# A change to a kernel

A Trainium2 kernel in raw Bass. Each change is traced through the code before it is run; then its result is given, and at the end why.

## The inputs

The reference program's inputs, by name, type and shape:

~~~text
x: float32 [3125, 160]
src: int32 [100000]
dst: int32 [100000]
edge_attr_3: float32 [100000, 3]
edge_attr_4: float32 [100000, 4]
edge_attr_64: float32 [100000, 64]
edge_attr_8: float32 [100000, 8]
node_vec1: float32 [3125, 1]
L0_gnn_Wsc0: float32 [64, 64]
L0_gnn_Wsc1: float32 [32, 32]
L0_gnn_Wl1_0: float32 [64, 64]
L0_gnn_Wl1_1: float32 [32, 32]
L0_gnn_Wfc1: float32 [8, 64]
L0_gnn_Wfc2: float32 [64, 64]
L0_gnn_Wfc3: float32 [64, 192]
L0_gnn_Wl2_s: float32 [96, 64]
L0_gnn_Wl2_v: float32 [96, 32]
L0_gnn_Wa: float32 [96, 1]
L1_gnn_W_skip0: float32 [64, 96]
L1_gnn_W_skip1: float32 [32, 32]
L1_gnn_W_nl0: float32 [64, 64]
L1_gnn_W_nl1: float32 [32, 32]
L1_gnn_W_fc1: float32 [64, 64]
L1_gnn_W_fc2: float32 [64, 224]
L1_gnn_W_out_s: float32 [96, 96]
L1_gnn_W_out_v: float32 [128, 32]
~~~

## The kernel

This version passes the check below. Parts that the changes do not touch are left out, as marked.

~~~python
from contextlib import ExitStack
import concourse.bass as bass
from concourse import mybir
from concourse.alu_op_type import AluOpType as ALU
F32 = mybir.dt.float32
I32 = mybir.dt.int32
ACT = mybir.ActivationFunctionType
AX = mybir.AxisListType
N, E = 3125, 100000
FT = 5
P = 128
NT = -(-N // P)
NP = NT * P
NC = NT // FT
assert NT % FT == 0
S, V = 64, 32
D = S + 3 * V
G = 4
NGRP = -(-E // (P * G))
NGRP += NGRP % 2
TILES = NGRP * G
EP = TILES * P
GE = G * P
WIN = 24
W8 = 8
SWEEP = -(-(N + 1) // W8)
ACCW = max(NP, N + WIN, SWEEP * W8 + WIN)
FEAT = 320
NTAB = 4
ZROWS = -(-(N + P) // (NGRP // 2))
TROWS = NGRP // 2 * ZROWS
OW = 96 + 96
GW = S + 5 * V
# ... lines 34 to 40 stand in the diff
RP = 112
RT = TILES // RP
assert RP * RT == TILES
NPAIR = TILES // 2
AHEAD = 3 * FT + 1
RING5 = 4
EPS = 1e-5
def since(eng, sem, count):
    if not isinstance(count, int) or count > 0:
        eng.wait_ge(sem, count)
# ... lines 51 to 55 left out
    first = min(-(-first // unroll) * unroll, total)
# ... lines 57 to 65 left out
def idle_matmuls(pe, bank, square, count, times=4):
    for _ in range(count):
        pe.matmul(bank, square, square.unsqueeze(1).to_broadcast([P, times, P]), start=True, stop=True)
# ... lines 69 to 72 left out
def gnn_kernel(nc, t, out):
    top = ExitStack()
    with top:
        def sb(ctx, name, shape, dt=F32):
            return ctx.enter_context(nc.sbuf_tensor(name, shape, dt))
        def pb(ctx, name, shape, dt=F32):
            return ctx.enter_context(nc.psum_tensor(name, shape, dt))
        def sem(ctx, name):
            return ctx.enter_context(nc.semaphore(name))
        src_f = sb(top, "src_f", [P, TILES])
        rel_f = sb(top, "rel_f", [P, TILES])
        dst_f = sb(top, "dst_f", [P, TILES])
        src_i = sb(top, "src_i", [P, TILES], I32)
        pad_off = sb(top, "pad_off", [P, TILES])
        base_i = sb(top, "base_i", [P, NGRP], I32)
        tile_i = sb(top, "tile_i", [P, TILES], I32)
        slot_f = sb(top, "slot_f", [P, NGRP])
        slot_rel = sb(top, "slot_rel", [P, NGRP])
        lane_f = sb(top, "lane_f", [P, 1])
        pos4 = sb(top, "pos4", [P, 4, WIN])
# ... lines 93 to 95 left out
        f1 = sb(top, "f1", [P, NT, D])
        xres = sb(top, "xres", [P, NT, D])
        a_col = sb(top, "a_col", [P, NT])
        a2_col = sb(top, "a2_col", [P, NT])
        win_ok = sb(top, "win_ok", [P, 1], I32)
        mv = sb(top, "mv", [P, NT, 2])
        rstd = sb(top, "rstd", [P, NT])
        ntmp = sb(top, "ntmp", [P, 2, NT])
# ... lines 104 to 117 left out
        with ExitStack() as cs:
# ... lines 119 to 121 left out
            c1, c1p = ExitStack(), ExitStack()
            base_f = sb(c1, "base_f", [P, NGRP])
            dst_i = sb(c1, "dst_i", [P, TILES], I32)
            slot_i = sb(c1, "slot_i", [P, NGRP], I32)
            lane_i = sb(c1, "lane_i", [P, 1], I32)
            cidx_i = sb(c1, "cidx_i", [P, 1], I32)
            cidx_f = sb(c1, "cidx_f", [P, 1])
            quad = sb(c1, "quad", [P, 4])
            mask4 = sb(c1, "mask4", [P, 4])
            posw = sb(c1, "posw", [P, WIN])
            tile_f = pad_off
            ones = sb(c1, "ones", [P, P])
            ext = sb(c1, "ext", [P, 6])
            w_s = sb(c1, "w_s", [S, 2, S])
            w_v = sb(c1, "w_v", [96, 2, 96])
            w_s2 = sb(c1, "w_s2", [S, 2, S])
            w_v2 = sb(c1, "w_v2", [96, 2, 96])
            xt = sb(c1, "xt", [P, 2, NP])
            xt_s, xt_v = xt[0:S, 0, :], xt[0:96, 1, :]
            dirs = xt[0:RP, 0, 0:RT * 3 * P].rearrange("p (a c e) -> p a c e", a=RT, c=3)
# ... lines 142 to 156 stand in the diff
            zeroed, dv, rdv, win_set, src_set = (sem(cs, n) for n in ("zeroed", "dv", "rdv", "win_set", "src_set"))
            dsq_done, droot_done = sem(cs, "dsq_done"), sem(cs, "droot_done")
            c2 = ExitStack()
            w1 = sb(c2, "w1", [16, P])
            w2 = sb(c2, "w2", [P, P])
            w3 = sb(c2, "w3", [P, 192])
# ... lines 163 to 167 left out
            gat = sb(c2, "gat", [P, 4, G, D])
            pos = sb(c2, "pos", [P, WIN])
            ohot = sb(c2, "ohot", [P, G, W8])
            sel = sb(c2, "sel", [P, 2, G, W8, 4])
            place = sb(c2, "place", [P, 2, 4, WIN])
# ... lines 173 to 176 left out
            ps_h1w, ps_h2w = (pb(c2, n, [P, 512]) for n in ("ps_h1", "ps_h2"))
            ps_h1, ps_h2 = ps_h1w[:, 0:256], ps_h2w[:, 0:256]
            ps_w = [pb(c2, f"ps_w{i}", [P, G, 256]) for i in range(2)]
            ps_p = pb(c2, "ps_p", [P, 512])
            ps_gw = pb(c2, "ps_g", [P, 2, 256])
# ... lines 182 to 198 left out
            bst = sb(c3, "bst", [P, NT, 6])
# ... lines 200 to 205 left out
            alpha = sb(c3, "alpha", [P, NT])
# ... lines 207 to 211 left out
            ps_r = [pb(c3, f"ps_r{i}", [P, 512]) for i in range(3)]
            ps_x = [pb(c3, f"ps_x{i}", [P, 4, P]) for i in range(2)]
# ... lines 214 to 246 left out
            gacc = sb(c4, "gacc", [P, D])
            gtmp = sb(c4, "gtmp", [P, 4, V])
            gfeat = sb(c4, "gfeat", [P, 3, P])
            ps_x4 = pb(c4, "ps_x4", [P, G, 512])
            ps_w4 = pb(c4, "ps_w4", [P, 2, 512])
            ps_o = pb(c4, "ps_o", [P, 2, 256])
            ps_d = pb(c4, "ps_d", [P, 2, 256])
# ... lines 254 to 267 left out
            upd = sb(c4, "upd", [P, 2, FT, D])
            bst5 = sb(c4, "bst5", [P, NT, 6])
            shift = sb(c4, "shift", [P, NT])
            orow = f1
            ps_so = [ps_x4[:, 2 * i:2 * i + 2, 0:FT * 96].rearrange("p h (a f) -> p h a f", a=FT) for i in range(2)]
            tin_a, tin_b = ([sem(cs, f"tin_{n}{i}") for i in range(NC)] for n in "ab")
# ... lines 274 to 281 left out
            def _(sp):
                def load_hot(g, r):
                    since(sp, hot4_done, g - 1)
                    sp.dma_start(dst_bc[:, r, :], t["hot_dst"][bass.ds(g, 1), :, :].squeeze(0)).then_inc(hot_in[r], 16)
                    sp.dma_start(dir_bc[:, r, :], t["hot_dir"][bass.ds(g, 1), :, :].squeeze(0)).then_inc(hot_in[r], 16)
                def load_edges(g, r):
                    sp.dma_start(ea64[:, r, :], t["ea64"][bass.ds(g, 1), :, :].squeeze(0)).then_inc(ea_in[r], 16)
                def load_src(g, r):
                    since(sp, same_done, g - 1)
# ... lines 291 to 316 stand in the diff
                    sp.dma_start(w2[S * h:S * h + S, S * h:S * h + S], t["L0_gnn_Wfc2"]).then_inc(w_in, 16)
                    sp.dma_start(w3raw[S * h:S * h + S, :], t["L0_gnn_Wfc3"]).then_inc(w_in, 16)
                sp.dma_start(y[:, :, :], t["ea4"]).then_inc(y_in, 16)
                def load_ea8(u, r):
# ... lines 321 to 327 stand in the diff
                    sp.wait_ge(dirs_ready, 1)
                    for a in range(RT):
                        sp.dma_start(sh_rows[:, a, 1:4, :], dirs[:, a, :, :]).then_inc(sh_out, 16)
                def spread_dirs(j):
                    sp.dma_start(t["hot_dir"][bass.ds(j * 2, 2), :, :].rearrange("g (k n c) e -> (g k) n (c e)", k=G, c=4),
                                 t["sh_rows"][bass.ds(j * 2 * G, 2 * G), :, :].rearrange("k c e -> k (c e)").unsqueeze(1)
                                 .to_broadcast([2 * G, W8, 4 * P])).then_inc(hot_out, 16)
                def load(u, j, r):
# ... lines 336 to 341 left out
                    if r == 0:
# ... lines 343 to 345 left out
                        sp.dma_start(t["hot_dst"][two, :, :].rearrange("g (k n) e -> (g k) n e", k=G),
                                     t["dst_rows"][two, :, :].rearrange("g k e -> (g k) e").unsqueeze(1)
                                     .to_broadcast([2 * G, 32, P])).then_inc(hot_out, 16)
# ... lines 349 to 366 left out
                for c in range(3):
                    q = slice(V * c, V * c + V)
# ... lines 369 to 377 left out
                for c in range(3):
                    q = slice(V * c, V * c + V)
# ... lines 380 to 382 left out
                for h in range(2):
                    q = slice(S * h, S * h + S)
                    sp.dma_start(wf1[q, q], t["L1_gnn_W_fc1"]).then_inc(w_in4, 16)
                    for c, at, lo, n in WF2_PARTS:
                        sp.dma_start(wf2[q, c, at:at + n], t["L1_gnn_W_fc2"][:, lo:lo + n]).then_inc(w_in4, 16)
# ... lines 388 to 394 left out
                for u in range(NT):
                    m, at = divmod(u, FT)
                    if u == AHEAD:
                        sp.wait_ge(r_ready, NT)
# ... lines 399 to 407 left out
                sp.wait_ge(y_out[0], 16 * (-(-NC // 2)))
                sp.wait_ge(y_out[1], 16 * (NC // 2))
                for r in range(3):
                    sp.wait_ge(feat_out[r], 16 * len(range(r, NT, 3)))
# ... lines 412 to 452 left out
                sp.wait_ge(o_out, 16 * NC)
            @block.gpsimd
            def _(pool):
                pool.memset(w_v[:, :, :], 0.0).then_inc(w_zero, 1)
# ... lines 457 to 460 left out
                pool.iota(lane_i[:, :], pattern=[[0, 1]], base=0, channel_multiplier=1).then_inc(lane_ok, 1)
                pool.iota(quad[:, :], pattern=[[1, 4]], base=0, channel_multiplier=0,
                          allow_small_or_imprecise_dtypes=True).then_inc(lane_ok, 1)
                pool.iota(posw[:, :], pattern=[[1, WIN]], base=P, channel_multiplier=0,
                          allow_small_or_imprecise_dtypes=True).then_inc(lane_ok, 1)
                for k in range(2):
                    pool.iota(rank_i[:, k:k + 1], pattern=[[0, 1]], base=(191 + k) << 23,
                              channel_multiplier=-(1 << 23)).then_inc(lane_ok, 1)
                pool.iota(pos[:, :], pattern=[[1, WIN]], base=0, channel_multiplier=0,
                          allow_small_or_imprecise_dtypes=True).then_inc(lane_ok, 1)
# ... lines 471 to 478 left out
                pool.wait_ge(f_out, 16 * NC)
                def gather(u, j, r):
# ... lines 481 to 485 left out
                    for k in range(G):
                        at = r % 4 * G + k
# ... lines 488 to 502 left out
                for u in range(NT):
# ... lines 504 to 508 left out
                    pool.tensor_copy(fst[:, r, 0, 96:FW].rearrange("p (c u) -> p c u", c=3)[:, :, 0:V],
                                     row[:, S:D].rearrange("p (c u) -> p c u", c=3))
                    pool.tensor_copy(fst[:, r, 1:4, 0:V], row[:, S:D].rearrange("p (c u) -> p c u", c=3))
# ... lines 512 to 522 left out
                def scatter(u, j, r):
# ... lines 524 to 527 left out
                    for k in range(2):
                        pool.indirect_dma_start(
                            out=t["tabs"][into[k]],
                            out_offset=bass.IndirectOffsetOnAxis(ap=sidx[:, r, k:k + 1], axis=0),
                            in_=summed[:, r, k, 0:OW], in_offset=None, compute_op=ALU.add,
# ... lines 533 to 539 left out
                def root5(m):
                    chunk = slice(m * FT, (m + 1) * FT)
                    first, var, scale, tmp = ntmp[:, 0, chunk], ntmp[:, 1, chunk], rstd[:, chunk], shift[:, chunk]
                    pool.wait_ge(lv5, m + 1)
                    link6(pool.tensor_tensor(first, var, a2_col[:, chunk], ALU.pow))
                    link6(pool.tensor_tensor(tmp, first, first, ALU.mult))
                    link6(pool.tensor_tensor(tmp, tmp, var, ALU.mult))
                    link6(pool.tensor_scalar(tmp, tmp, -0.5, 1.5, ALU.mult, ALU.add))
                    link6(pool.tensor_tensor(scale, first, tmp, ALU.mult))
                    link6(pool.tensor_tensor(tmp, mv[:, chunk, 0], scale, ALU.mult))
                    pool.tensor_scalar(tmp, tmp, -1.0, None, ALU.mult).then_inc(shift_done, 1)
                pool.memset(a2_col[:, :], -0.5).then_inc(half_set, 1)
                pool.wait_ge(half_set, 1)
                for m in range(NC):
                    root5(m)
            @block.scalar
            def _(act):
# ... lines 557 to 566 stand in the diff
                    act.wait_ge(n_ready, u + 1)
                    act.activation(frow[:, m, at, :], ps_n[u % 4][:, 0:D], ACT.Copy,
                                   scale=a_col[:, u:u + 1]).then_inc(f_ready, 1)
                    if at == FT - 1:
# ... lines 571 to 579 stand in the diff
                act.wait_ge(w_in, 16 * 6)
                act.activation(w3[:, :], w3raw[:, :], ACT.Copy, scale=1.0 / 8.0).then_inc(w3_ok, 1)
                def collect(u, r):
                    act.wait_ge(part_ready, u + 1)
                    since(act, agg_done, u - 1)
                    act.activation(parts[:, r % 2, :], ps_p[:, 0:FEAT], ACT.Copy).then_inc(part_done, 1)
                def gelus(u, j, r):
                    act.wait_ge(h1_ready, u + 1)
                    since(act, h2_ready, u - 1)
                    act.activation(h1[:, r % 2, :], ps_h1[:, :], ACT.Gelu_apprx_tanh,
                                   scale=8.0 ** -0.5).then_inc(g1_done, 1)
# ... lines 591 to 595 left out
                    act.activation(h2[:, r % 2, :], ps_h2[:, :], ACT.Gelu_apprx_tanh,
                                   scale=1.0 / 8.0).then_inc(g2_done, 1)
                    if r % 4 == 0 and runs(u + 4, NGRP):
                        since(act, prod_done, u - 8)
                        act.activation(gidx[:, (r // 4 + 1) % 4, :], src_i[:, bass.ds(u * G + 4 * G, 4 * G)],
                                       ACT.Copy).then_inc(gidx_done, 1)
# ... lines 602 to 611 left out
                act.activation(r_s[0:S, 0, :], r_raw[0:S, 0, 0:65], ACT.Copy, scale=inv).then_inc(r_ok, 1)
                act.activation(r_s[96:P, 1, :], r_raw[96:P, 1, 0:65], ACT.Copy, scale=inv * 3.0 ** -0.5).then_inc(r_ok, 1)
                for c in range(3):
                    act.activation(r_v[S:P, 1 + c, V * c:V * c + V], r_raw[S:P, 3, 0:V], ACT.Copy, scale=inv).then_inc(r_ok, 1)
                act.activation(r_v[0:96, 0, :], r_raw[0:96, 2, :], ACT.Copy, scale=inv).then_inc(r_ok, 1)
# ... lines 617 to 619 left out
                def out_rows(u):
                    m, at = divmod(u, FT)
                    act.wait_ge(y_ready, u + 1)
                    if at == 0 and m >= 2:
                        act.wait_ge(y_out[m % 2], 16 * (m // 2))
                    act.activation(f1[:, u, 0:D], ps_y[u % 2][:, 0:D], ACT.Copy)
                    act.activation(skrow[:, m % 2, at, :], ps_y[u % 2][:, D:D + OW], ACT.Copy).then_inc(y_done, 1)
                def root(m):
                    tiles = slice(m * FT, (m + 1) * FT)
# ... lines 629 to 631 left out
                for c, square in enumerate((nrm[:, 0, :], nrm[:, 1, :], rel_f[:, :])):
                    act.activation(square, sh[:, :, c], ACT.Square).then_inc(square_done, 1)
                root(0)
                for m in range(NC):
                    for u in range(m * FT, (m + 1) * FT):
# ... lines 637 to 639 left out
                        act.activation(xt2_v[:, u % 2, :], ps_x[u % 2][0:96, 1, :], ACT.Copy).then_inc(xt2_done, 1)
# ... lines 641 to 650 left out
                act.activation(ro_s[0:V, :], ro_raw[0:V, 0, :], ACT.Copy, scale=inv * 3.0 ** -0.5).then_inc(ro_ok, 1)
                act.activation(ro_s[V:S, :], ro_raw[V:S, 0, :], ACT.Copy, scale=inv).then_inc(ro_ok, 1)
                act.activation(ro_s[S:P, :], ro_raw[S:P, 0, :], ACT.Copy, scale=inv).then_inc(ro_ok, 1)
                for k in range(2):
                    for q in range(4):
                        cross = q == 3 or (k == 1 and q == 1)
                        act.activation(ro_v[V * q:V * q + V, k, :], ro_raw[V * q:V * q + V, 1 + k, :], ACT.Copy,
                                       scale=inv * (2.0 ** -0.5 if cross else 1.0)).then_inc(ro_ok, 1)
# ... lines 659 to 668 left out
                def step(s, j, r):
# ... lines 670 to 674 left out
                    if runs(u, NPAIR):
                        act.wait_ge(o_ready, u + 1)
                        since(act, d_ready, u - 1)
                        act.activation(msg[:, ur % 2, :, 0:96], ps_o[:, :, 0:96], ACT.Copy).then_inc(os_done, 1)
                    u, uj, ur = lagged(s, j, r, 2, 4)
                    if runs(u, NPAIR):
# ... lines 681 to 683 left out
                        act.activation(summed[:, ur, :, :], ps_d[:, :, 0:LW], ACT.Copy).then_inc(sum_done, 1)
# ... lines 685 to 690 left out
                def normalise(m):
                    act.wait_ge(shift_done, m + 1)
                    for u in range(m * FT, (m + 1) * FT):
                        act.activation(orow[:, u, :], orow[:, u, :], ACT.Identity, scale=rstd[:, u:u + 1],
                                       bias=shift[:, u:u + 1]).then_inc(on_done, 1)
                act.activation(shift[:, 0:1], rstd[:, 0:1], ACT.Sigmoid)
                for m in range(NC + 1):
                    if m < NC:
# ... lines 699 to 706 left out
            def window_sums(pe, part, at, r, ready):
                v0, v1 = 2 * S, 2 * S + 96
                for c in range(3):
                    pe.matmul(ps_g[r][V * c:V * c + V, 72:96], part[:, v0 + V * c:v0 + V * c + V], at[:, 0, :],
                              start=True, stop=True)
                for c in range(3):
                    pe.matmul(ps_g[r][96:P, 72:96], part[:, v1 + V * c:v1 + V * c + V], at[:, 1 + c, :],
                              start=c == 0, stop=c == 2)
                for h in range(2):
                    last = pe.matmul(ps_g[r][S * h:S * h + S, 0:72], part[:, S * h:S * h + S],
                                     at[:, h:h + 3, :].rearrange("p c w -> p (c w)"), start=True, stop=True)
                last.then_inc(ready, 1)
            @block.tensor
            def _(pe):
                pe.wait_ge(consts, 1)
                idle_matmuls(pe, ps_warm[:, :], ones[:, :], 5)
# ... lines 723 to 739 stand in the diff
                pe.wait_ge(f_ready, NT)
                pe.wait_ge(res_ready, NT)
                pe.wait_ge(w_in, 16 * 6)
                pe.wait_ge(w3_ok, 1)
                def layer1(u, r, j):
                    pe.wait_ge(ea8_in[r], 16 * (j + 1))
# ... lines 746 to 800 left out
                def nodes():
                    def update(u):
                        since(pe, xp_done, u - 2)
                        here = slice(u * P, u * P + P)
# ... lines 805 to 811 left out
                    def turn(u):
# ... lines 813 to 815 left out
                        pe.transpose(ps_x[u % 2][0:96, 1, :], xres[:, u, S:D], ident[:, :]).then_inc(tr_done, 1)
# ... lines 817 to 844 left out
                def second_layer(gather):
# ... lines 846 to 854 left out
                    def step(s, j, r):
# ... lines 856 to 858 left out
                        if runs(s, NPAIR):
                            pe.wait_ge(relu_done, j * 2 + r // 2 + 1)
                            since(pe, feat_done, s)
                            at = slice(P * (r % 2), P * (r % 2) + P)
# ... lines 863 to 899 left out
                def sweep_gather(g, r, turn):
                    for k in range(G):
# ... lines 902 to 904 left out
                        with pe.Fori(0, NT) as b:
                            settled(pe, goh_done, q * NT + b + 1, passed_g)
                            pe.transpose(ps_x4[:, 2, 3 * P:4 * P], goh[:, :], ident[:, :]).then_inc(gt_ready, 1)
                            settled(pe, goht_done, q * NT + b + 1, passed_g)
                            pe.matmul(ps_x4[:, 3, 0:D], goht[:, :], f1[:, bass.ds(b, 1), 0:D].squeeze(1),
# ... lines 910 to 938 left out
                for m in range(NC):
# ... lines 940 to 942 left out
                    for n, part in enumerate((tsum[:, m % 2, :, :], tabs[:, m % RING5, 2, :, :], tabs[:, m % RING5, 3, :, :])):
# ... lines 944 to 947 left out
                                             start=n == 0, stop=n == 2)
                    last.then_inc(so_ready, 1)
            @block.vector
            def _(dve):
                done = [0]
                def first(ins):
# ... lines 954 to 998 stand in the diff
                dve.wait_ge(zeroed, 2)
                dve.wait_ge(y_in, 16)
                rowed = [0]
                def linkr(ins):
                    rowed[0] += 1
                    ins.then_inc(rdv, 1)
# ... lines 1005 to 1010 left out
                def row_sums():
                    linkr(dve.tensor_tensor(dsq, dsq, dtmp, ALU.add))
                    linkr(dve.tensor_tensor(dtmp, dirs[:, :, 2, :], dirs[:, :, 2, :], ALU.mult))
                def row_last():
                    dve.tensor_tensor(dsq, dsq, dtmp, ALU.add).then_inc(dsq_done, 1)
# ... lines 1016 to 1021 left out
                def row_factor():
                    linkr(dve.tensor_scalar(dtmp, dtmp, -0.5 * 3.0 ** 0.5, 1.5 * 3.0 ** 0.5, ALU.mult, ALU.add))
                    linkr(dve.tensor_tensor(dinv, dinv, dtmp, ALU.mult))
                def row_dirs():
                    dve.tensor_tensor(dirs, dirs, dinv.unsqueeze(2).to_broadcast([RP, RT, 3, P]),
                                      ALU.mult).then_inc(dirs_ready, 1)
                def select(u, r, rel, count):
                    since(dve, sel_ready, count - 1)
                    dve.tensor_tensor(ohot[:, :, :], pos[:, 0:W8].unsqueeze(1).to_broadcast([P, G, W8]),
                                      rel.unsqueeze(2).to_broadcast([P, G, W8]), ALU.is_equal).then_inc(hot_done, 1)
                    dve.wait_ge(hot_done, count)
                    dve.tensor_tensor(sel[:, r, :, :, :], ohot[:, :, :].unsqueeze(3).to_broadcast([P, G, W8, 4]),
                                      y[:, bass.ds(u * G, G), :].unsqueeze(2).to_broadcast([P, G, W8, 4]),
                                      ALU.mult).then_inc(sel_ready, 1)
                def positions(r, slot):
                    dve.tensor_scalar(place[:, r, :, :], pos4[:, :, :], slot, None, ALU.is_equal).then_inc(place_ready, 1)
                def products(u, j, r):
# ... lines 1039 to 1041 left out
                    dve.tensor_tensor(feats[:, h, :, 0:2 * S].rearrange("p k (a s) -> p k a s", a=2),
                                      ps_w[h][:, :, 0:2 * S].rearrange("p k (a s) -> p k a s", a=2),
                                      gat[:, r, :, 0:S].unsqueeze(2).to_broadcast([P, G, 2, S]), ALU.mult)
                    gv = gat[:, r, :, S:D].rearrange("p k (c u) -> p k c u", c=3)
                    for to, at in ((2 * S, 2 * S), (2 * S + 96, 2 * S + V)):
                        last = dve.tensor_tensor(feats[:, h, :, to:to + 96].rearrange("p k (c u) -> p k c u", c=3),
                                                 ps_w[h][:, :, at:at + V].unsqueeze(2).to_broadcast([P, G, 3, V]),
                                                 gv, ALU.mult)
                    last.then_inc(prod_done, 1)
                def add_window(r, base):
                    for acc, at, n in ((acc_a, 0, 3), (acc_b, 72, 1)):
                        part = acc[:, :, bass.ds(base, WIN)]
# ... lines 1054 to 1085 left out
                def general():
                    positions(0, lane_f[:, 0:1])
                    def step(u, j, r):
# ... lines 1089 to 1100 left out
                        dve.tensor_copy(dcur[:, :], dst_f[:, bass.ds(u * G, G)]).then_inc(cur_done, 1)
                        with dve.Fori(0, SWEEP) as n:
# ... lines 1103 to 1108 left out
                            dve.tensor_scalar(dcur[:, :], dcur[:, :], float(-W8), None, ALU.add).then_inc(cur_done, 1)
                    steps(dve, NGRP, step, 12, 4)
                def nodes():
# ... lines 1112 to 1119 left out
                    def updated(u):
                        here, ps = xres[:, u, :], ps_r[u % 3]
                        dve.wait_ge(r_ready, u + 1)
                        dve.tensor_tensor(alpha[:, u:u + 1], ps[:, S:S + 1], a2_col[:, u:u + 1], ALU.mult).then_inc(al_done, 1)
# ... lines 1124 to 1126 left out
                        dve.scalar_tensor_tensor(here[:, S:D], ps[:, 65:161], alpha[:, u:u + 1], here[:, S:D],
                                                 ALU.mult, ALU.add).then_inc(xp_done, 1)
                        dve.wait_ge(xp_done, u + 1)
                        dve.bn_stats(bst[:, u, :], here).then_inc(bs_done, 1)
                    def squares():
                        dve.wait_ge(square_done, 3)
                        link(dve.tensor_tensor(nrm[:, 0, :], nrm[:, 0, :], nrm[:, 1, :], ALU.add))
                        dve.tensor_tensor(nrm[:, 0, :], nrm[:, 0, :], rel_f[:, :], ALU.add).then_inc(sq_done, 1)
# ... lines 1135 to 1146 left out
                    for m in range(NC):
# ... lines 1148 to 1155 left out
                        dve.tensor_scalar(ntmp[:, 1, tiles], mv[:, tiles, 1], EPS, None, ALU.add).then_inc(ln_var, 1)
# ... lines 1157 to 1159 left out
                        for u in chunk:
                            dve.tensor_scalar(xres[:, u, :], xres[:, u, :], mv[:, u, 0:1], rstd[:, u:u + 1],
                                              ALU.subtract, ALU.mult).then_inc(x1_done, 1)
                    parts[NC - 2]()
                def second_layer(sweep):
                    def window_hot(g, r, turn):
                        dve.wait_ge(hot_in[r], 32 * (turn + 1))
                        since(dve, x_ready, g - 1)
                        dve.scalar_tensor_tensor(hot[:, r, :], dst_bc[:, r, :], slot_f[:, bass.ds(g, 1)], dir_bc[:, r, :],
                                                 ALU.is_equal, ALU.mult).then_inc(hot4_done, 1)
                    def equal(g, r, turn):
                        dve.wait_ge(sb_in[r], 16 * (turn + 1))
                        since(dve, d_ready, 2 * (g - 1))
                        dve.tensor_tensor(same[:, r, :, :], src_bc[:, r, :, :],
                                          src_f[:, bass.ds(g * G, G)].unsqueeze(2).to_broadcast([P, G, P]),
                                          ALU.is_equal).then_inc(same_done, 1)
# ... lines 1176 to 1182 left out
                    def finish(u, r):
# ... lines 1184 to 1188 left out
                        dve.tensor_tensor(msg[:, r % 2, :, 96:OW], ps_o[:, :, 128:224],
                                          ash[:, :, :, :].rearrange("p k c u -> p k (c u)"), ALU.add).then_inc(ov_done, 1)
                    def target(u, r):
# ... lines 1192 to 1196 left out
                        dve.tensor_tensor(sidx[:, r, :], moved[:, r % 2, :], src_f[:, two], ALU.add).then_inc(sidx_done, 1)
# ... lines 1198 to 1226 left out
                def sweep(g):
                    for k in range(G):
# ... lines 1229 to 1232 left out
                        dve.tensor_copy(gcur[:, :], dst_f[:, bass.ds(q, 1)]).then_inc(gcur_done, 1)
                        with dve.Fori(0, NT) as b:
                            settled(dve, gcur_done, q * (NT + 1) + b + 1, passed_g)
                            dve.tensor_scalar(goh[:, :], lane[:, :], gcur[:, 0:1], None, ALU.is_equal).then_inc(goh_done, 1)
# ... lines 1237 to 1240 left out
                            dve.tensor_scalar(gcur[:, :], gcur[:, :], float(-P), None, ALU.add).then_inc(gcur_done, 1)
# ... lines 1242 to 1256 left out
                        dve.scalar_tensor_tensor(gacc[:, 0:V], v[1], y[1], gtmp[:, 3, :], ALU.mult, ALU.add).then_inc(gstep, 1)
                        settled(dve, gstep, q * 2 + 2, passed)
                        dve.scalar_tensor_tensor(gfeat[:, 0, 0:V], v[2], y[2], gacc[:, 0:V],
                                                 ALU.mult, ALU.add).then_inc(gfeat_done, 1)
# ... lines 1261 to 1276 left out
                def pair(m):
                    dve.wait_ge(tin_a[m], 32)
                    since(dve, so_ready, m - 1)
                    dve.tensor_tensor(tsum[:, m % 2, :, :], tabs[:, m % RING5, 0, :, :], tabs[:, m % RING5, 1, :, :],
                                      ALU.add).then_inc(pair_done, 1)
                def update5(m):
# ... lines 1283 to 1286 left out
                    dve.tensor_tensor(upd[:, r, :, S:D].rearrange("p a (c u) -> p a c u", c=3),
                                      so[:, 1, :, :].rearrange("p a (c u) -> p a c u", c=3),
                                      sg[:, r, :, S:96].unsqueeze(2).to_broadcast([P, FT, 3, V]), ALU.mult).then_inc(upd_done, 1)
                    dve.wait_ge(upd_done, m + 1)
                    dve.tensor_tensor(orow[:, chunk, 0:S], xres[:, chunk, 0:S], upd[:, r, :, 0:S], ALU.add)
                    dve.tensor_tensor(orow[:, chunk, S:D].rearrange("p a (u c) -> p a c u", c=3),
                                      xres[:, chunk, S:D].rearrange("p a (c u) -> p a c u", c=3),
                                      upd[:, r, :, S:D].rearrange("p a (c u) -> p a c u", c=3), ALU.add).then_inc(res_done, 1)
# ... lines 1295 to 1301 left out
                    dve.tensor_scalar(ntmp[:, 1, chunk], mv[:, chunk, 1], EPS, None, ALU.add).then_inc(lv5, 1)
# ... lines 1303 to 1309 left out
def layer_norm_scale(dve, link, ntmp, rstd, root_ready, tiles, turn):
    root, var, scale = ntmp[:, 0, tiles], ntmp[:, 1, tiles], rstd[:, tiles]
# ... lines 1312 to 1318 left out
    first = -(-max(lag + 2, head) // unroll) * unroll
# ... lines 1320 to 1375 left out
~~~

## The check

Each version is built for the chip and then run in the instruction-level simulator with its race detector on. The run must end, and the outputs must be finite and agree with the reference within bounds. A version can fail by a data race, a semaphore race, a deadlock, NaN or inf, wrong values, a read of memory that it has not written, or a refusal by the build. The simulator fills memory that was never written with NaN and refuses most reads of bytes that still belong to an earlier tile.

## Change 1, to the kernel above

~~~diff
--- before.py
+++ after.py
@@ -34,7 +34,7 @@
 FW = 288
 LW = OW + 1
 ROWS_IN, ROWS_FROM, ROWS_ROOT, ROWS_OUT, CATCH_UP = 2, 4, 9, 14, 16
-RESIDUAL_AT = 15
+LOADS_AT = 15
 CHUNK = (0, 32, 160)
 WF2_PARTS = ((0, 0, 160, 32), (0, 32, 0, 64), (1, 0, 64, 96), (1, 96, 192, 32),
              (2, 0, 128, 32), (2, 32, 192, 32), (2, 64, 128, 32), (2, 96, 192, 32))
@@ -142,15 +142,13 @@
             dsq, dinv, dtmp = (xt[0:RP, 1, k * RT * P:(k + 1) * RT * P].rearrange("p (a e) -> p a e", a=RT) for k in range(3))
             frow = sb(c1, "frow", [P, NC, FT, D])
             ps_n = [pb(c1p, f"ps_n{i}", [P, 512]) for i in range(4)]
-            ps_c = [pb(c1p, f"ps_c{i}", [P, 512]) for i in range(2)]
             ps_e = pb(c1p, "ps_e", [P, 512])
             ps_warm = pb(c1p, "ps_warm", [P, 512])
             c1p.close()
             idx_in, tile_in, src_in, lane_ok = (sem(cs, n) for n in ("idx_in", "tile_in", "src_in", "lane_ok"))
             dirs_in, dirs_ready, sh_out = (sem(cs, n) for n in ("dirs_in", "dirs_ready", "sh_out"))
-            wl_in, ws_in, wn_scaled = (sem(cs, n) for n in ("wl_in", "ws_in", "wn_scaled"))
-            x_in, a_in = sem(cs, "x_in"), sem(cs, "a_in")
-            xt_in = [sem(cs, f"xt_in{i}") for i in range(NC)]
+            wn_in, wn_scaled, a_in = (sem(cs, n) for n in ("wn_in", "wn_scaled", "a_in"))
+            x_in = [sem(cs, f"x_in{i}") for i in range(NC)]
             f_out = sem(cs, "f_out")
             consts, ext_done, cnt_ps = (sem(cs, n) for n in ("consts", "ext_done", "cnt_ps"))
             n_ready, f_ready, res_ready = (sem(cs, n) for n in ("n_ready", "f_ready", "res_ready"))
@@ -291,26 +289,24 @@
                     sp.dma_start(src_bc[:, r, :, :].rearrange("p k e -> p (k e)"),
                                  t["src_rows"][bass.ds(g, 1), :].to_broadcast([P, GE])).then_inc(sb_in[r], 16)
                 sp.wait_ge(w_zero, 1)
-                sp.dma_start(w_s[:, 0, :], t["L0_gnn_Wl1_0"]).then_inc(wl_in, 16)
+                sp.dma_start(w_s[:, 0, :], t["L0_gnn_Wl1_0"]).then_inc(wn_in, 16)
+                sp.dma_start(w_s[:, 1, :], t["L0_gnn_Wsc0"]).then_inc(wn_in, 16)
                 for c in range(3):
-                    sp.dma_start(w_v[V * c:V * c + V, 0, V * c:V * c + V], t["L0_gnn_Wl1_1"]).then_inc(wl_in, 16)
+                    for k, name in enumerate(("L0_gnn_Wl1_1", "L0_gnn_Wsc1")):
+                        sp.dma_start(w_v[V * c:V * c + V, k, V * c:V * c + V], t[name]).then_inc(wn_in, 16)
                 for m in range(NC):
                     here = slice(m * FT * P, (m + 1) * FT * P)
-                    sp.dma_start(xt_s[:, here], t["xt"][0:S, here]).then_inc(xt_in[m], 16)
+                    sp.dma_start(xt_s[:, here], t["xt"][0:S, here]).then_inc(x_in[m], 16)
                 sp.dma_start(dst_i[:, :], t["dst_col"]).then_inc(idx_in, 16)
                 sp.dma_start(base_i[:, :], t["dst_first"][0:1, :].to_broadcast([P, NGRP])).then_inc(idx_in, 16)
                 sp.dma_start(tile_i[:, :], t["tile_first"][0:1, :].to_broadcast([P, TILES])).then_inc(tile_in, 16)
                 for k in range(G):
                     sp.dma_start(slot_i[32 * k:32 * k + 32, :],
                                  t["slot_first"][k:k + 1, :].to_broadcast([32, NGRP])).then_inc(tile_in, 16)
-                sp.dma_start(w_s[:, 1, :], t["L0_gnn_Wsc0"]).then_inc(ws_in, 16)
-                for c in range(3):
-                    sp.dma_start(w_v[V * c:V * c + V, 1, V * c:V * c + V], t["L0_gnn_Wsc1"]).then_inc(ws_in, 16)
                 sp.dma_start(src_i[:, :], t["src_col"]).then_inc(src_in, 16)
-                sp.wait_ge(n_ready, RESIDUAL_AT)
+                sp.wait_ge(n_ready, LOADS_AT)
                 ea3_rows = t["ea3_rows"].rearrange("(a p) c e -> p a c e", p=RP)
                 sh_rows = t["sh_rows"].rearrange("(a p) c e -> p a c e", p=RP)
-                sp.dma_start(xres[:, :, :], t["x_rows"]).then_inc(x_in, 16)
                 sp.wait_ge(w_zero, 3)
                 for h in range(2):
                     sp.dma_start(w1[8 * h:8 * h + 8, S * h:S * h + S], t["L0_gnn_Wfc1"]).then_inc(w_in, 16)
@@ -321,7 +317,7 @@
                     since(sp, h1_ready, u - 1)
                     sp.dma_start(ea8[:, r, :], t["ea8"][:, bass.ds(u * 256, 256)]).then_inc(ea8_in[r], 16)
                 def load_rows():
-                    sp.wait_ge(n_ready, 2 * NT)
+                    sp.wait_ge(n_ready, NT)
                     for a in range(RT):
                         sp.dma_start(dirs[:, a, :, :], ea3_rows[:, a, :, :]).then_inc(dirs_in, 16)
                 def store_rows():
@@ -557,10 +553,11 @@
                 act.dma_start(a_col[:, :], t["a_col"]).then_inc(a_in, 16)
                 for m in range(NC):
                     here = slice(m * FT * P, (m + 1) * FT * P)
-                    act.dma_start(xt_v[:, here], t["xt"][S:D, here]).then_inc(xt_in[m], 16)
-                act.wait_ge(wl_in, 16 * 4)
-                act.activation(w_s2[:, 0, :], w_s[:, 0, :], ACT.Copy, scale=1.0 / 8.0).then_inc(wn_scaled, 1)
-                act.activation(w_v2[:, 0, :], w_v[:, 0, :], ACT.Copy, scale=float(V) ** -0.5).then_inc(wn_scaled, 1)
+                    act.dma_start(xt_v[:, here], t["xt"][S:D, here]).then_inc(x_in[m], 16)
+                    act.dma_start(xres[:, m * FT:(m + 1) * FT, :], t["x_rows"][:, m * FT:(m + 1) * FT, :]).then_inc(x_in[m], 16)
+                act.wait_ge(wn_in, 16 * 8)
+                act.activation(w_s2[:, :, :], w_s[:, :, :], ACT.Copy, scale=1.0 / 8.0).then_inc(wn_scaled, 1)
+                act.activation(w_v2[:, :, :], w_v[:, :, :], ACT.Copy, scale=float(V) ** -0.5).then_inc(wn_scaled, 1)
                 act.wait_ge(a_in, 16)
                 for u in range(NT):
                     m, at = divmod(u, FT)
@@ -571,9 +568,6 @@
                         act.wait_ge(f_ready, u + 1)
                         act.dma_start(tile_rows(t["f0"], m),
                                       frow[:, m, :, :]).then_inc(f_out, 16)
-                act.wait_ge(ws_in, 16 * 4)
-                act.activation(w_s2[:, 1, :], w_s[:, 1, :], ACT.Copy, scale=1.0 / 8.0).then_inc(wn_scaled, 1)
-                act.activation(w_v2[:, 1, :], w_v[:, 1, :], ACT.Copy, scale=float(V) ** -0.5).then_inc(wn_scaled, 1)
                 act.wait_ge(src_in, 16)
                 act.activation(gidx[:, 0, :], src_i[:, 0:4 * G], ACT.Copy).then_inc(gidx_done, 1)
                 act.activation(src_f[:, :], src_i[:, :], ACT.Copy).then_inc(src_set, 1)
@@ -723,17 +717,13 @@
                 pe.wait_ge(wn_scaled, 2)
                 for u in range(NT):
                     if u % FT == 0:
-                        pe.wait_ge(xt_in[u // FT], 32)
+                        pe.wait_ge(x_in[u // FT], 48)
                     since(pe, f_ready, u - 3)
+                    since(pe, res_ready, u - 3)
+                    parts_n = ps_n[u % 4][:, 0:2 * D].rearrange("p (k f) -> p k f", k=2)
                     here = slice(u * P, u * P + P)
-                    pe.matmul(ps_n[u % 4][:, 0:S], xt_s[:, here], w_s2[:, 0, :], start=True, stop=True)
-                    pe.matmul(ps_n[u % 4][:, S:D], xt_v[:, here], w_v2[:, 0, :], start=True, stop=True).then_inc(n_ready, 1)
-                pe.wait_ge(wn_scaled, 4)
-                for u in range(NT):
-                    since(pe, res_ready, u - 1)
-                    here = slice(u * P, u * P + P)
-                    pe.matmul(ps_c[u % 2][:, 0:S], xt_s[:, here], w_s2[:, 1, :], start=True, stop=True)
-                    pe.matmul(ps_c[u % 2][:, S:D], xt_v[:, here], w_v2[:, 1, :], start=True, stop=True).then_inc(n_ready, 1)
+                    pe.matmul(parts_n[:, :, 0:S], xt_s[:, here], w_s2[:, :, :], start=True, stop=True)
+                    pe.matmul(parts_n[:, :, S:D], xt_v[:, here], w_v2[:, :, :], start=True, stop=True).then_inc(n_ready, 1)
                 pe.wait_ge(ext_done, 1)
                 pe.wait_ge(consts, 3)
                 pe.matmul(ps_e[:, 0:1], ones[:, :], ext[:, 2:3], start=True, stop=True).then_inc(cnt_ps, 1)
@@ -954,45 +944,64 @@
                     done[0] += 1
                     ins.then_inc(dv, 1)
                     dve.wait_ge(dv, done[0])
-                dve.wait_ge(lane_ok, 6)
-                first(dve.tensor_scalar(cidx_i[:, :], lane_i[:, :], 3, None, ALU.bitwise_and))
-                first(dve.tensor_copy(cidx_f[:, :], cidx_i[:, :]))
-                first(dve.tensor_scalar(mask4[:, :], quad[:, :], cidx_f[:, 0:1], None, ALU.is_equal))
-                first(dve.tensor_tensor(pos4[:, :, :], posw[:, :].unsqueeze(1).to_broadcast([P, 4, WIN]),
-                                        mask4[:, :].unsqueeze(2).to_broadcast([P, 4, WIN]), ALU.mult))
-                first(dve.tensor_scalar(pos4[:, :, :], pos4[:, :, :], -float(P), None, ALU.add))
-                first(dve.tensor_scalar(lane_i[:, :], lane_i[:, :], 2, W8 - 1, ALU.logical_shift_right, ALU.bitwise_and))
-                first(dve.tensor_copy(lane_f[:, :], lane_i[:, :]))
-                dve.wait_ge(idx_in, 32)
-                first(dve.tensor_copy(dst_f[:, :], dst_i[:, :]))
-                first(dve.tensor_copy(base_f[:, :], base_i[:, :]))
-                first(dve.tensor_tensor(rel_f[:, :].rearrange("p (g k) -> p g k", k=G),
-                                        dst_f[:, :].rearrange("p (g k) -> p g k", k=G),
-                                        base_f[:, :].unsqueeze(2).to_broadcast([P, NGRP, G]), ALU.subtract))
-                first(dve.tensor_reduce(ext[:, 0:1], rel_f[:, :], AX.X, ALU.max))
-                first(dve.tensor_reduce(ext[:, 1:2], rel_f[:, :], AX.X, ALU.min))
-                first(dve.tensor_scalar(ext[:, 0:1], ext[:, 0:1], float(WIN), None, ALU.is_ge))
-                first(dve.tensor_scalar(ext[:, 1:2], ext[:, 1:2], 0.0, None, ALU.is_lt))
-                first(dve.tensor_tensor(ext[:, 2:3], ext[:, 0:1], ext[:, 1:2], ALU.add))
-                dve.wait_ge(tile_in, 16 * (1 + G))
-                first(dve.tensor_copy(tile_f[:, :], tile_i[:, :]))
-                first(dve.tensor_tensor(tile_f[:, :], dst_f[:, :], tile_f[:, :], ALU.subtract))
-                first(dve.tensor_reduce(ext[:, 3:4], tile_f[:, :], AX.X, ALU.max))
-                first(dve.tensor_reduce(ext[:, 4:5], tile_f[:, :], AX.X, ALU.min))
-                first(dve.tensor_scalar(ext[:, 3:4], ext[:, 3:4], float(W8), None, ALU.is_ge))
-                first(dve.tensor_scalar(ext[:, 4:5], ext[:, 4:5], 0.0, None, ALU.is_lt))
-                first(dve.tensor_tensor(ext[:, 3:4], ext[:, 3:4], ext[:, 4:5], ALU.add))
-                dve.tensor_tensor(ext[:, 2:3], ext[:, 2:3], ext[:, 3:4], ALU.add).then_inc(ext_done, 1)
-                first(dve.tensor_copy(slot_f[:, :], slot_i[:, :]))
-                first(dve.tensor_scalar(slot_f[:, :], slot_f[:, :], lane_f[:, 0:1], None, ALU.add))
-                first(dve.tensor_tensor(slot_rel[:, :], slot_f[:, :], base_f[:, :], ALU.subtract))
+                def lanes():
+                    dve.wait_ge(lane_ok, 6)
+                    first(dve.tensor_scalar(cidx_i[:, :], lane_i[:, :], 3, None, ALU.bitwise_and))
+                    first(dve.tensor_copy(cidx_f[:, :], cidx_i[:, :]))
+                    first(dve.tensor_scalar(mask4[:, :], quad[:, :], cidx_f[:, 0:1], None, ALU.is_equal))
+                    first(dve.tensor_tensor(pos4[:, :, :], posw[:, :].unsqueeze(1).to_broadcast([P, 4, WIN]),
+                                            mask4[:, :].unsqueeze(2).to_broadcast([P, 4, WIN]), ALU.mult))
+                    first(dve.tensor_scalar(pos4[:, :, :], pos4[:, :, :], -float(P), None, ALU.add))
+                    first(dve.tensor_scalar(lane_i[:, :], lane_i[:, :], 2, W8 - 1, ALU.logical_shift_right, ALU.bitwise_and))
+                    first(dve.tensor_copy(lane_f[:, :], lane_i[:, :]))
+                def group_rel():
+                    dve.wait_ge(idx_in, 32)
+                    first(dve.tensor_copy(dst_f[:, :], dst_i[:, :]))
+                    first(dve.tensor_copy(base_f[:, :], base_i[:, :]))
+                    first(dve.tensor_tensor(rel_f[:, :].rearrange("p (g k) -> p g k", k=G),
+                                            dst_f[:, :].rearrange("p (g k) -> p g k", k=G),
+                                            base_f[:, :].unsqueeze(2).to_broadcast([P, NGRP, G]), ALU.subtract))
+                def group_ext():
+                    first(dve.tensor_reduce(ext[:, 0:1], rel_f[:, :], AX.X, ALU.max))
+                    first(dve.tensor_reduce(ext[:, 1:2], rel_f[:, :], AX.X, ALU.min))
+                def tile_rel():
+                    dve.wait_ge(tile_in, 16 * (1 + G))
+                    first(dve.tensor_copy(tile_f[:, :], tile_i[:, :]))
+                    first(dve.tensor_tensor(tile_f[:, :], dst_f[:, :], tile_f[:, :], ALU.subtract))
+                def tile_ext():
+                    first(dve.tensor_reduce(ext[:, 3:4], tile_f[:, :], AX.X, ALU.max))
+                    first(dve.tensor_reduce(ext[:, 4:5], tile_f[:, :], AX.X, ALU.min))
+                def judge():
+                    first(dve.tensor_scalar(ext[:, 0:1], ext[:, 0:1], float(WIN), None, ALU.is_ge))
+                    first(dve.tensor_scalar(ext[:, 1:2], ext[:, 1:2], 0.0, None, ALU.is_lt))
+                    first(dve.tensor_tensor(ext[:, 2:3], ext[:, 0:1], ext[:, 1:2], ALU.add))
+                    first(dve.tensor_scalar(ext[:, 3:4], ext[:, 3:4], float(W8), None, ALU.is_ge))
+                    first(dve.tensor_scalar(ext[:, 4:5], ext[:, 4:5], 0.0, None, ALU.is_lt))
+                    first(dve.tensor_tensor(ext[:, 3:4], ext[:, 3:4], ext[:, 4:5], ALU.add))
+                    dve.tensor_tensor(ext[:, 2:3], ext[:, 2:3], ext[:, 3:4], ALU.add).then_inc(ext_done, 1)
+                def slots():
+                    first(dve.tensor_copy(slot_f[:, :], slot_i[:, :]))
+                    first(dve.tensor_scalar(slot_f[:, :], slot_f[:, :], lane_f[:, 0:1], None, ALU.add))
+                    first(dve.tensor_tensor(slot_rel[:, :], slot_f[:, :], base_f[:, :], ALU.subtract))
+                    first(dve.tensor_tensor(a2_col[:, :], a_col[:, :], a_col[:, :], ALU.mult))
                 dve.wait_ge(a_in, 16)
-                first(dve.tensor_tensor(a2_col[:, :], a_col[:, :], a_col[:, :], ALU.mult))
-                dve.wait_ge(x_in, 16)
                 for u in range(NT):
-                    dve.wait_ge(n_ready, NT + u + 1)
-                    dve.scalar_tensor_tensor(xres[:, u, :], ps_c[u % 2][:, 0:D], a_col[:, u:u + 1], xres[:, u, :],
+                    dve.wait_ge(n_ready, u + 1)
+                    dve.scalar_tensor_tensor(xres[:, u, :], ps_n[u % 4][:, D:2 * D], a_col[:, u:u + 1], xres[:, u, :],
                                              ALU.mult, ALU.add).then_inc(res_ready, 1)
+                    if u == 4:
+                        lanes()
+                    if u == 9:
+                        group_rel()
+                    if u == 12:
+                        group_ext()
+                    if u == 15:
+                        tile_rel()
+                    if u == 18:
+                        tile_ext()
+                    if u == 21:
+                        judge()
+                slots()
                 dve.wait_ge(cnt_ps, 1)
                 dve.tensor_scalar(win_ok[:, :], ps_e[:, 0:1], 0.0, None, ALU.is_equal).then_inc(win_set, 1)
                 dve.wait_ge(win_set, 1)
~~~

### Trace

1. The hunks in order.
- Constant `RESIDUAL_AT` is renamed `LOADS_AT`, still 15.
- Allocation: `ps_c` (two banks) goes; `wl_in` and `ws_in` merge into `wn_in`; `x_in` becomes a list of NC semaphores and replaces `xt_in`.
- SP loads: eight weight DMAs on `wn_in`, `xt_s` chunks on `x_in[m]`, the whole `xres` DMA removed, `sp.wait_ge(n_ready, LOADS_AT)`.
- `load_rows` waits for `n_ready >= NT` instead of `2 * NT`.
- ACT: `xt_v` and `xres` chunks on `x_in[m]`; both weight halves scaled after `wn_in >= 128`.
- ACT: the second scaling block and its `ws_in` wait are removed.
- PE: one loop; each matmul writes both halves into `ps_n[u % 4]` through `parts_n`; waits on `x_in` 48, `f_ready` and `res_ready`.
- DVE: the setup chain is split into functions and interleaved with the residual loop, which now reads `ps_n[u % 4][:, D:2 * D]` after `n_ready >= u + 1`.

2. Constants. NT = ceil(3125/128) = 25, NC = 5, D = 64 + 96 = 160, FT = 5. `ps_n[i]` is `[P, 512]` fp32, which is 2048 bytes per partition, one whole bank each.

3. Leftover names. The constant, `wl_in`, `ws_in`, `xt_in` and the scalar `x_in` are all replaced in the printed hunks. The second-layer `x_ready` is a different semaphore. Whether an omitted line names any removed object cannot be read, and nothing is assumed about it.

4. `wn_in`. SP posts 2 + 3·2 = 8 DMAs of 16 each, total 128. The only wait is `act.wait_ge(wn_in, 16 * 8)`, the full total, so no partial count can meet it. The `w_v` memset is ordered before these DMAs by `sp.wait_ge(w_zero, 1)`, which stands above all eight. `wn_scaled` now receives 2 increments and PE waits for 2. The wait for 4 left with the second loop.

5. `x_in[m]`. Increments come from SP `xt_s` (16), ACT `xt_v` (16) and ACT `xres` (16), total 48, and PE waits for 48 at u = 0, 5, 10, 15, 20. Does the removed `dve.wait_ge(x_in, 16)` leave `xres` unguarded? DVE trip u waits for `n_ready >= u + 1`, raised by a matmul that follows `pe.wait_ge(x_in[u // FT], 48)`. For u = 7 that is `x_in[1]`, covering `xres[:, 5:10, :]`. The chain through PE closes it.

6. Matmul shapes. `parts_n` is `[128, 2, 160]` over columns 0..319. The first matmul has lhsT `[64, 128]` and rhs `w_s2` `[64, 2, 64]`, writing columns 0..63 and 160..223. The second has lhsT `[96, 128]` and rhs `[96, 2, 96]`, writing 64..159 and 224..319. Both outputs stay inside one bank, with 128 and 192 columns, under 512. Both use `start=True, stop=True`. The Trainium skill, "PSUM — Partial Sum Buffer", states that `first_mm` clears bits and not data, so the second matmul leaves the first one's columns readable. Columns 0..159 hold the `Wl1` product and 160..319 the `Wsc` product, matching the two readers. Whether the builder has a rule on a strided three-dimensional matmul output, the Trainium skill does not say.

7. Bank reuse by PE. Trip u waits for `f_ready >= u - 3` and `res_ready >= u - 3`. For u = 0..3 the count is at most 0 and `since` skips it, with banks 0..3 fresh. For u = 4, bank 0, both counts are 1, so ACT and DVE have finished tile 0. For u = 24, bank 0, both counts are 21, so tile 20 is read. Write after read is covered on both readers.

8. The two readers of one bank. ACT runs `act.wait_ge(n_ready, u + 1)` and then `act.activation(frow[:, m, at, :], ps_n[u % 4][:, 0:D], ACT.Copy, ...)`. DVE runs `dve.wait_ge(n_ready, u + 1)` and then `dve.scalar_tensor_tensor(xres[:, u, :], ps_n[u % 4][:, D:2 * D], ...)`. Is either ordered against the other?
- Before the change DVE read `ps_c`, banks that ACT never touched in this phase.
- At u = 0 ACT's earlier waits are `wn_in`, `a_in` and `n_ready >= 1`. DVE's printed waits are `a_in` and `n_ready >= 1`.
- The DVE loop has no wait on `f_ready`, and the ACT loop has none on `res_ready`. The whole ACT loop is visible across the diff and lines 567 to 570.
- Both instructions are released by the same increment of `n_ready`, and both cover all 128 partitions of `ps_n[0]`, so all four quadrants of one bank.
The Trainium skill, "PSUM — Partial Sum Buffer", states that a ScalarE read paired with a VectorE read on one bank and quadrant raises `PSUM_COLLISION`, even at disjoint columns, and that colliding reads return wrong data. Columns 0..159 against 160..319 therefore do not separate them. The same pair recurs at u = 12 on bank 0 and u = 24 on bank 0, and on every other trip. This is an unordered PSUM bank conflict, first at tile 0.

9. Deadlock. DVE stalls at u = 4 on `lane_ok >= 6`, at u = 9 on `idx_in >= 32`, and at u = 15 on `tile_in >= 80`. The index DMAs are issued by SP before `sp.wait_ge(n_ready, LOADS_AT)`, so they do not depend on PE progress past `w_zero`. The five printed top iotas, one in a loop of two, give 1 + 1 + 1 + 2 + 1 = 6; Pool lines 457 to 460 above them are left out. `judge()` at u = 21 raises `ext_done`, which PE needs only after its loop. No cycle appears in the printed lines.

10. `n_ready` totals. It now ends at 25. `load_rows` waits for 25, meaning the last matmul reading `xt` has completed before `dirs`, which aliases `xt`, is overwritten; matmuls complete in program order per the Trainium skill, "TensorE: Matmul & The Clock Gate". The wait for 15 is reachable. It used to precede the `xres` load and now delays the later loads on SP, the weight loads first.

11. DVE reordering. `judge` reads `ext[:, 0:2]` from `group_ext` (u = 12) and `ext[:, 3:5]` from `tile_ext` (u = 18), each linked by `first`. `tile_rel` reads `dst_f` from u = 9. `slots` reads `slot_i` after the `tile_in` wait, `lane_f` from u = 4, `base_f` from u = 9 and `a_col` after `a_in`. The inserted residual instructions touch only `xres`, `a_col` and PSUM, so neighbours share no written bytes. The `dv` count follows trace order and stays consistent.

12. Space. Two PSUM banks are freed and SBUF does not grow, so no sum is needed.

13. Weighing. Semaphore counts, shapes, values and progress close on printed lines. The open fault is step 8: ACT and DVE read `ps_n[u % 4]` with no ordering on any schedule, since both hang on the same `n_ready` count. A build refusal of the strided output would come earlier but has no support in the printed material. The forecast is a data race, a PSUM bank conflict on `ps_n[0]` at u = 0.

Verdict before the run: it fails with a data race (chance of passing: 10 in 100).

### Result

The version failed with a data race.

~~~text
PsumBankConflict: PSUM bank conflict (core 0): Activation READ(ps_n0) and the earlier DVE READ(ps_n0) both use PSUM bank 0, partitions 0-31, and nothing orders them: the earlier instruction is DVE instruction #1 and engine Activation is only synchronized with DVE instructions through #0.
Prior Instruction I-5913 : DVE TensorScalarPtr wait:S[n_ready]>=1 out=[dt.float32@xres_set:[[4000, 128], [1, 160]]] in=[dt.float32@ps_n0_set+160:[[512, 128], [1, 160]], dt.float32@a_col_set:[[25, 128], [1, 1]], dt.float32@xres_set:[[4000, 128], [1, 160]]] op0=AluOpType.mult reverse0=False op1=AluOpType.add reverse1=False apply_transpose=False is_tensor_scalar_addr=False is_scalar_tensor_tensor=True is_tensor_tensor_scan=False negate_second_output=False  update:S[res_ready]++1
Current Instruction I-1941 : ACT Activation wait:S[n_ready]>=1 out=[dt.float32@frow_set:[[4000, 128], [1, 160]]] in=[dt.float32@ps_n0_set:[[512, 128], [1, 160]], 0, dt.float32@a_col_set:[[25, 128], [1, 1]], 0] func=ActivationFunctionType.Copy  update:S[f_ready]++1
~~~

## Trying a fix

Step 8 found this. The message's Activation read of `ps_n0` and DVE instruction #1, offset 160 of `ps_n0`, both wait only `n_ready` >= 1. The repair can order the two readers per tile: one wait in the DVE loop suffices, since `f_ready` already counts ACT's reads.

~~~diff
--- before.py
+++ after.py
@@ -988,4 +988,5 @@
                 for u in range(NT):
                     dve.wait_ge(n_ready, u + 1)
+                    dve.wait_ge(f_ready, u + 1)
                     dve.scalar_tensor_tensor(xres[:, u, :], ps_n[u % 4][:, D:2 * D], a_col[:, u:u + 1], xres[:, u, :],
                                              ALU.mult, ALU.add).then_inc(res_ready, 1)
~~~

DVE now reads tile u after ACT's read, and ACT reads that bank again at u + 4 only after PE's `res_ready` wait. ACT's printed loop never waits on DVE directly, and PE needs only tile u - 4, so no cycle forms. Later `f_ready` increments follow the counted ones on ACT. The main risk is `ps_e`, whose bank likely moved with the removal of `ps_c` and may meet a second-phase tensor, guarded by left-out lines. Chance of passing: 84 in 100.

The patched version passed the check.

The run confirms that one wait per tile orders the two readers and that the loop ends; the patched version was not run on a chip. The patch cures the fault. It gives up the overlap of the two reads of one tile, which one bank cannot allow. The kept `n_ready` wait is redundant, since `f_ready` implies it. The `ps_e` risk was a guess about left-out lines; the check reported nothing there.

## Why change 1 failed

The deciding rule is in the Trainium skill, "PSUM — Partial Sum Buffer": two engines that access one bank and quadrant at the same time collide, reads against reads and disjoint columns included. Before the change VectorE read `ps_c`, and in this loop ScalarE was the only reader of `ps_n`. By that page a chip would be harmed too when the reads overlap: an error status and wrong read data (not run on a chip).

The trace in hindsight. Step 8 decided it, and it holds. The doubt of steps 6 and 13 about the strided matmul output is settled for the build, which accepted it; the patched version keeps the same `parts_n` form. Step 3 (names in omitted lines) is settled the same way. Step 9 rested partly on left-out Pool lines; the patched version keeps the printed interleaving and ended. The trace named no second fault, and the passing run showed none.

To carry over. When a change moves two matmul results into one PSUM bank, list every engine that accesses that bank and check that any two engines on the same quadrant of it are ordered, by a wait on the other's completion or by a chain of waits through a third engine. A shared wait on the producer and disjoint columns do not keep ScalarE and VectorE apart.
